# Decayed linear attention, RMS norm, sigmoid gate and top-8 router gate

A Trainium2 kernel in raw Bass, and a series of changes to it. Each change is traced through the code, then its result is given.

The kernel runs 32 steps; each step projects one pair of heads for one of four batches, and odd and even steps alternate between two batches. `build` appends closures to five lists in `prog`, one per engine, and a step calls `point` at eight places, A to H, to mix in weight splitting, layer norm, the router and the closing normalisation. The matmuls built by `mm3` work on high and low F32R halves (such as `XH`/`XL`, `WH`/`WL`, `GH`/`GL`), and PE writes the eight PSUM banks PB, PS, PT, PO, PY and PM. Order between engines comes only from counted semaphores: `then_inc` raises a count, and `wait` appends a `wait_ge` unless that engine has already awaited as much. PM is shared by many stages, and `pm_free` makes PE wait for the last recorded reader before each reuse.

## The inputs

The reference program's inputs, by name, type and shape:

~~~text
L0_attn_hidden_states: float32 [4, 512, 512]
L0_attn_slope_rate: float32 [16, 1, 1]
L0_attn_w_qkv: float32 [6144, 512]
L0_attn_w_gate: float32 [2048, 512]
L0_attn_w_out: float32 [512, 2048]
L0_attn_norm_w: float32 [2048]
L0_ffn_router_weight: float32 [64, 512]
L0_ffn_router_bias: float32 [64]
L0_ffn_expert_bias: float32 [64, 512]
~~~

## The kernel

This version passes the check below.

~~~python
from contextlib import ExitStack
import concourse.bass as bass
from concourse import mybir
F32 = mybir.dt.float32
F32R = mybir.dt.float32r
ALU = mybir.AluOpType
ACT = mybir.ActivationFunctionType
AX = mybir.AxisListType
NB = 4
T = 512
H = 512
NH = 16
HD = 128
NE = 64
C = 128
NPAIR = NH // 2
STEPS = 2 * NPAIR * 2
LN_EPS = 1e-5
RMS_EPS = 1e-6
NA = 4
WARM = 14
def build(nc, x, wp, nw, slope, rw, rb, eb, out):
    def half(j):
        return j // 16
    def pair(j):
        return (j % 16) // 2
    def bl(j):
        return j % 2
    def batch(j):
        return 2 * half(j) + bl(j)
    def load(j):
        return j // 2
    with ExitStack() as ctx:
        def sb(name, shape, dt=F32):
            return ctx.enter_context(nc.sbuf_tensor(name, shape, dt))
        def pb(name):
            return ctx.enter_context(nc.psum_tensor(name, [128, 512], F32))
        def sem(name):
            return ctx.enter_context(nc.semaphore(name))
        XH = sb("XH", [128, 2, 4, T], F32R)
        XL = sb("XL", [128, 2, 4, T], F32R)
        WH = sb("WH", [128, 4, 1024], F32R)
        WL = sb("WL", [128, 4, 1024], F32R)
        OH = sb("OH", [128, 1024], F32R)
        OL = sb("OL", [128, 1024], F32R)
        STG = sb("STG", [128, 3, 1024])
        Y = sb("Y", [128, 2, 4, H])
        Q = sb("Q", [128, 2, T])
        K = sb("K", [128, 2, T])
        G = sb("G", [128, 2, T])
        V = sb("V", [128, 2, 4, 2 * HD])
        P = sb("P", [128, T])
        QD = sb("QD", [128, 3 * C])
        KD = sb("KD", [128, 3 * C])
        KV = sb("KV", [128, 3 * C])
        GF = sb("GF", [128, T])
        GH = sb("GH", [128, 2, T], F32R)
        GL = sb("GL", [128, 2, T], F32R)
        O2 = sb("O2", [128, T])
        SS = sb("SS", [128, 2, T])
        D = sb("D", [128, NH, C])
        QE = sb("QE", [128, NH, C])
        XG = sb("XG", [128, 3, 4, H])
        XF = sb("XF", [128, 2, H])
        RW = sb("RW", [128, 4, NE])
        RH = sb("RH", [128, 4, 128], F32R)
        RL = sb("RL", [128, 4, 128], F32R)
        RB = sb("RB", [NE, 1])
        EB = sb("EB", [NE, H])
        LG = sb("LG", [NE, T])
        WT = sb("WT", [NE, T])
        L = sb("L", [128, 4, NE])
        SC = sb("SC", [128, 4, NE])
        RP = sb("RP", [128, 4, NE])
        M8 = sb("M8", [128, 4, 8])
        mx = sb("mx", [128, 4])
        zs = sb("zs", [128, 4])
        rz = sb("rz", [128, 4])
        sw = sb("sw", [128, 4])
        ident = sb("ident", [128, 128])
        ones = sb("ones", [128, 128])
        half_ = sb("half_", [128, 4])
        ix = sb("ix", [128, C])
        iq = sb("iq", [128, C])
        ik = sb("ik", [128, 1])
        NW = sb("NW", [128, NH])
        SL = sb("SL", [128, NH])
        NS = sb("NS", [128, NH])
        KE = sb("KE", [128, NH])
        BE = sb("BE", [128, NH])
        st6 = sb("st6", [128, 4, 6])
        mv = sb("mv", [128, 4, 2])
        ve = sb("ve", [128, 4])
        rs = sb("rs", [128, 4])
        sv = sb("sv", [128, 4])
        rr = sb("rr", [128, 4])
        PB = [pb("PB0"), pb("PB1")]
        PS = pb("PS")
        PT = pb("PT")
        PO = pb("PO")
        PY = [pb("PY0"), pb("PY1")]
        PM = pb("PM")
        s_x = [sem(f"s_x{i}") for i in range(4)]
        s_xf = [sem(f"s_xf{i}") for i in range(2)]
        s_stg = [sem(f"s_stg{i}") for i in range(3)]
        s_sl = sem("s_sl")
        s_nw = sem("s_nw")
        s_rw = sem("s_rw")
        s_rb = sem("s_rb")
        s_eb = sem("s_eb")
        s_out = [sem(f"s_out{i}") for i in range(2)]
        s_dc = sem("s_dc")
        s_pc = sem("s_pc")
        s_ac = sem("s_ac")
        s_id = sem("s_id")
        s_ix = sem("s_ix")
        s_da = sem("s_da")
        s_de = sem("s_de")
        s_D = sem("s_D")
        s_ns = sem("s_ns")
        s_wu = sem("s_wu")
        s_qe = sem("s_qe")
        s_ke = sem("s_ke")
        s_ve = sem("s_ve")
        s_rs = sem("s_rs")
        s_xn = sem("s_xn")
        s_xt = sem("s_xt")
        s_xh = sem("s_xh")
        s_xl = sem("s_xl")
        s_r = sem("s_r")
        s_lg = sem("s_lg")
        s_lb = sem("s_lb")
        s_lt = sem("s_lt")
        s_lm = sem("s_lm")
        s_le = sem("s_le")
        s_w = sem("s_w")
        s_wt = sem("s_wt")
        s_wc = sem("s_wc")
        s_f = sem("s_f")
        s_fa = sem("s_fa")
        s_fg = sem("s_fg")
        s_p = sem("s_p")
        s_e = sem("s_e")
        s_s = sem("s_s")
        s_t = sem("s_t")
        s_kd = sem("s_kd")
        s_u = sem("s_u")
        s_kv = sem("s_kv")
        s_pm = sem("s_pm")
        s_qd = sem("s_qd")
        s_o = sem("s_o")
        s_g = sem("s_g")
        s_gh = sem("s_gh")
        s_gl = sem("s_gl")
        s_sq = sem("s_sq")
        s_ss = sem("s_ss")
        s_wh = sem("s_wh")
        s_wl = sem("s_wl")
        s_wha = sem("s_wha")
        s_wld = sem("s_wld")
        s_y = sem("s_y")
        s_ya = sem("s_ya")
        s_sm = sem("s_sm")
        s_sv = sem("s_sv")
        s_rr = sem("s_rr")
        s_fy = sem("s_fy")
        s_fo = sem("s_fo")
        s_fd = sem("s_fd")
        s_gt = sem("s_gt")
        s_xe = sem("s_xe")
        s_z = sem("s_z")
        prog = {e: [] for e in ("pe", "act", "dve", "pool", "sp")}
        waited = {e: {} for e in prog}
        def do(e, f):
            prog[e].append(f)
        def wait(e, s, v):
            if v > waited[e].get(s.name, 0):
                waited[e][s.name] = v
                prog[e].append(lambda eng: eng.wait_ge(s, v))
        own = {"dve": [s_dc, 0], "pool": [s_pc, 0], "act": [s_ac, 0]}
        def chain(e, f):
            o = own[e]
            o[1] += 1
            do(e, lambda eng: f(eng).then_inc(o[0], 1))
            wait(e, o[0], o[1])
        def mm3(eng, o, ah, al, bh, bl_, first, last):
            eng.matmul(o, ah, bh, start=first, stop=False)
            eng.matmul(o, ah, bl_, start=False, stop=False)
            return eng.matmul(o, al, bh, start=False, stop=last)
        def f32(ap):
            return ap.bitcast(F32)
        def small_loads():
            do("sp", lambda e: e.dma_start(NW[:, :], nw).then_inc(s_nw, 16))
            do("sp", lambda e: e.dma_start(RW[:, :, :], rw).then_inc(s_rw, 16))
            do("sp", lambda e: e.dma_start(RB[:, :], rb).then_inc(s_rb, 16))
            do("sp", lambda e: e.dma_start(EB[:, :], eb).then_inc(s_eb, 16))
        def keep_warm(n):
            def pe(e):
                for _ in range(n):
                    e.matmul(PT[:, 0:128], O2[:, 0:128], O2[:, 0:128], start=True, stop=True)
            do("pe", pe)
        def warm_up():
            do("dve", lambda e: e.memset(O2[:, 0:129], 0.0).then_inc(s_wu, 1))
            wait("act", s_wu, 1)
            do("act", lambda e: e.activation(O2[:, 128:129], O2[:, 128:129], ACT.Exp))
            wait("pe", s_wu, 1)
            keep_warm(WARM)
        def constants():
            do("pool", lambda e: e.iota(ix[:, :], [[1, C]], base=0, channel_multiplier=-1,
                                        allow_small_or_imprecise_dtypes=True).then_inc(s_pc, 1))
            do("pool", lambda e: e.memset(ident[:, :], 0.0).then_inc(s_pc, 1))
            own["pool"][1] += 2
            wait("pool", s_pc, 2)
            do("pool", lambda e: e.tensor_scalar(ix[:, :], ix[:, :], 0.0, None, ALU.max).then_inc(s_ix, 1))
            do("pool", lambda e: e.affine_select(out=ident[:, :], in_=ident[:, :], compare_op=ALU.not_equal,
                                                 fill=1.0, base=0, pattern=[[-1, 128]],
                                                 channel_multiplier=1).then_inc(s_id, 1))
            do("pool", lambda e: e.iota(ik[:, :], [[0, 1]], base=C - 1, channel_multiplier=-1,
                                        allow_small_or_imprecise_dtypes=True).then_inc(s_ix, 1))
            do("pool", lambda e: e.iota(iq[:, :], [[1, C]], base=1, channel_multiplier=0,
                                        allow_small_or_imprecise_dtypes=True).then_inc(s_ix, 1))
            do("pool", lambda e: e.memset(half_[:, :], -0.5).then_inc(s_pc, 1))
            own["pool"][1] += 1
            do("pool", lambda e: e.memset(ones[:, :], 1.0).then_inc(s_id, 1))
            do("pool", lambda e: e.memset(SS[:, 0, :], 0.0).then_inc(s_z, 1))
            do("pool", lambda e: e.memset(SS[:, 1, :], 0.0).then_inc(s_z, 1))
            do("pool", lambda e: e.memset(f32(RH[:, :, :]), 0.0).then_inc(s_id, 1))
            do("pool", lambda e: e.memset(f32(RL[:, :, :]), 0.0).then_inc(s_id, 1))
            wait("dve", s_sl, 16)
            do("dve", lambda e: e.tensor_scalar(NS[:, :], SL[:, :], -1.0, None, ALU.mult).then_inc(s_ns, 1))
        def decays():
            wait("act", s_ns, 1)
            wait("act", s_ix, 3)
            for h in range(NA):
                do("act", lambda e, h=h: e.activation(D[:, h, :], ix[:, :], ACT.Exp, scale=NS[:, h:h + 1])
                   .then_inc(s_de, 1))
            for h in range(NA):
                do("act", lambda e, h=h: e.activation(QE[:, h, :], iq[:, :], ACT.Exp, scale=NS[:, h:h + 1])
                   .then_inc(s_qe, 1))
            do("act", lambda e: e.activation(KE[:, :], NS[:, :], ACT.Exp, scale=ik[:, 0:1]).then_inc(s_ke, 1))
            do("act", lambda e: e.activation(BE[:, :], NS[:, :], ACT.Exp, scale=float(C)).then_inc(s_ke, 1))
        def causal(a, b, n):
            wait("pool", s_de, n)
            do("pool", lambda e: e.affine_select(out=D[:, a:b, :], in_=D[:, a:b, :], compare_op=ALU.is_ge,
                                                 fill=0.0, base=0, pattern=[[0, b - a], [1, C]],
                                                 channel_multiplier=-1).then_inc(s_D, 1))
        def decay_args(dst, src):
            wait("dve", s_ix, 3)
            n = NH - NA
            do("dve", lambda e: e.tensor_tensor(
                dst[:, NA:, :], src[:, :].unsqueeze(1).to_broadcast([128, n, C]),
                NS[:, NA:].unsqueeze(2).to_broadcast([128, n, C]), ALU.mult).then_inc(s_da, 1))
        def decays_d():
            wait("act", s_da, 1)
            do("act", lambda e: e.activation(D[:, NA:, :], D[:, NA:, :], ACT.Exp).then_inc(s_de, 1))
            causal(NA, NH, NA + 1)
        def decays_q():
            wait("act", s_da, 2)
            do("act", lambda e: e.activation(QE[:, NA:, :], QE[:, NA:, :], ACT.Exp).then_inc(s_qe, 1))
        def router_parts():
            wait("dve", s_rw, 16)
            wait("dve", s_id, 4)
            chain("dve", lambda e: e.tensor_copy(RH[:, :, 0:NE], RW[:, :, :]))
            do("dve", lambda e: e.tensor_tensor(RL[:, :, 0:NE], RW[:, :, :], f32(RH[:, :, 0:NE]),
                                                ALU.subtract).then_inc(s_r, 1))
        hi_done, lo_done = {}, {}
        parts = {("dve", "h"): [s_wh, 0], ("act", "h"): [s_wha, 0],
                 ("pool", "l"): [s_wl, 0], ("dve", "l"): [s_wld, 0]}
        def w_load(n):
            g, c = divmod(n, 5)
            if n >= 3:
                for d in lo_done[n - 3]:
                    wait("sp", *d)
            do("sp", lambda e: e.dma_start(STG[:, n % 3, :], wp[g % NPAIR, c]).then_inc(s_stg[n % 3], 16))
        def w_ready(e, n):
            wait(e, *hi_done[n])
            for d in lo_done[n]:
                wait(e, *d)
        def w_high(n, en="dve"):
            g, c = divmod(n, 5)
            src = STG[:, n % 3, :]
            wait(en, s_stg[n % 3], 16 * (n // 3 + 1))
            hi = WH[:, c, :] if c < 4 else OH[:, :]
            if g:
                j = 2 * g - 1
                if c < 4:
                    wait(en, s_p, 8 * j + 2 * c + 2)
                else:
                    wait(en, s_y, 4 * (j + 1))
            if c == 4:
                wait(en, s_nw, 16)
                p = g % NPAIR
                for r in range(2):
                    part = STG[:, n % 3, r * 512:(r + 1) * 512]
                    chain(en, lambda e, part=part, r=r: e.tensor_scalar(
                        part, part, NW[:, 2 * p + r:2 * p + r + 1], None, ALU.mult))
            d = parts[en, "h"]
            d[1] += 1
            hi_done[n] = tuple(d)
            if en == "act":
                do(en, lambda e: e.activation(hi, src, ACT.Copy).then_inc(s_wha, 1))
            else:
                do(en, lambda e: e.tensor_copy(hi, src).then_inc(s_wh, 1))
        def w_low(n, cuts=(("pool", 0, 1024),)):
            c = n % 5
            hi, lo = (WH[:, c, :], WL[:, c, :]) if c < 4 else (OH[:, :], OL[:, :])
            lo_done.setdefault(n, [])
            for en, a, b in cuts:
                wait(en, *hi_done[n])
                d = parts[en, "l"]
                d[1] += 1
                lo_done[n].append(tuple(d))
                do(en, lambda e, a=a, b=b, d=d: e.tensor_tensor(
                    lo[:, a:b], STG[:, n % 3, a:b], f32(hi[:, a:b]), ALU.subtract).then_inc(d[0], 1))
            if cuts[-1][2] == 1024 and n + 3 < 5 * 16:
                w_load(n + 3)
        def w_split(n):
            w_high(n)
            w_low(n)
        def x_load(b, ts=range(4)):
            if b == 3:
                wait("sp", s_fy, ts[0] + 1)
            for t in ts:
                do("sp", lambda e, t=t: e.dma_start(XG[:, b % 3, t, :], x[b, t * 128:(t + 1) * 128, :])
                   .then_inc(s_x[t], 16))
        nrm = [0]
        def stats(b, t0=0, t1=4):
            ts = range(t0, t1)
            nrm[0] += 1
            k = nrm[0]
            for t in ts:
                wait("dve", s_x[t], 16 * (b + 1))
                do("dve", lambda e, t=t: e.bn_stats(st6[:, t, :], XG[:, b % 3, t, :]).then_inc(s_dc, 1))
                own["dve"][1] += 1
            wait("dve", s_dc, own["dve"][1])
            for t in ts:
                do("dve", lambda e, t=t: e.bn_aggr(mv[:, t, :], st6[:, t, :]).then_inc(s_dc, 1))
                own["dve"][1] += 1
            wait("dve", s_dc, own["dve"][1])
            do("dve", lambda e: e.tensor_scalar(ve[:, t0:t1], mv[:, t0:t1, 1], LN_EPS, None, ALU.add)
               .then_inc(s_ve, 1))
            wait("pool", s_pc, 3)
            wait("pool", s_ve, k)
            do("pool", lambda e: e.tensor_tensor(rs[:, t0:t1], ve[:, t0:t1], half_[:, t0:t1], ALU.pow)
               .then_inc(s_rs, 1))
            for t in ts:
                stats_at[4 * b + t] = k
        stats_at = {}
        def norm(b, t):
            wait("dve", s_rs, stats_at[4 * b + t])
            xt = XG[:, b % 3, t, :]
            do("dve", lambda e: e.tensor_scalar(
                xt, xt, mv[:, t, 0:1], rs[:, t:t + 1], ALU.subtract, ALU.mult).then_inc(s_xn, 1))
        pm_read = [None]
        def pm_free():
            if pm_read[0] is not None:
                wait("pe", *pm_read[0])
        def turn(b, t, bank):
            n = 4 * b + t + 1
            wait("pe", s_id, 1)
            wait("pe", s_xn, n)
            if bank is PM:
                pm_free()
                pm_read[0] = (s_xl, n)
            def pe(e):
                for a in range(4):
                    i = e.transpose(bank[:, a * 128:(a + 1) * 128],
                                    XG[:, b % 3, t, a * 128:(a + 1) * 128], ident[:, :])
                i.then_inc(s_xt, 1)
            do("pe", pe)
            src = bank[:, :].rearrange("p (a n) -> p a n", a=4)
            dh = XH[:, b % 2, :, t * 128:(t + 1) * 128]
            wait("act", s_xt, n)
            do("act", lambda e: e.activation(dh, src, ACT.Copy).then_inc(s_xh, 1))
        def turn_low(b, t, bank):
            n = 4 * b + t + 1
            src = bank[:, :].rearrange("p (a n) -> p a n", a=4)
            dh = XH[:, b % 2, :, t * 128:(t + 1) * 128]
            dl = XL[:, b % 2, :, t * 128:(t + 1) * 128]
            wait("dve", s_xh, n)
            do("dve", lambda e: e.tensor_tensor(dl, src, f32(dh), ALU.subtract).then_inc(s_xl, 1))
        def ffn_logits(b):
            wait("pe", s_r, 1)
            wait("pe", s_xl, 4 * b + 4)
            pm_free()
            pm_read[0] = (s_lb, b + 1)
            def pe(e):
                for a in range(4):
                    i = mm3(e, PM[:, :], RH[:, a, :], RL[:, a, :], XH[:, b % 2, a, :], XL[:, b % 2, a, :],
                            a == 0, a == 3)
                i.then_inc(s_lg, 1)
            do("pe", pe)
            wait("act", s_lg, b + 1)
            wait("act", s_rb, 16)
            do("act", lambda e: e.activation(LG[:, :], PM[0:NE, :], ACT.Identity, bias=RB[:, 0:1])
               .then_inc(s_lb, 1))
        def ffn_top(b):
            wait("pe", s_lb, b + 1)
            pm_free()
            pm_read[0] = (s_lm, b + 1)
            def pe(e):
                for t in range(4):
                    i = e.transpose(PM[:, t * NE:(t + 1) * NE], LG[:, t * 128:(t + 1) * 128],
                                    ident[0:NE, 0:NE])
                i.then_inc(s_lt, 1)
            do("pe", pe)
            src = PM[:, 0:4 * NE].rearrange("p (t e) -> p t e", t=4)
            wait("dve", s_lt, b + 1)
            chain("dve", lambda e: e.tensor_reduce(mx[:, :], src, AX.X, ALU.max))
            do("dve", lambda e: e.tensor_tensor(L[:, :, :], src, mx[:, :].unsqueeze(2).to_broadcast([128, 4, NE]),
                                                ALU.subtract).then_inc(s_lm, 1))
            wait("act", s_lm, b + 1)
            do("act", lambda e: e.activation(L[:, :, :], L[:, :, :], ACT.Exp).then_inc(s_le, 1))
            wait("dve", s_le, b + 1)
            chain("dve", lambda e: e.tensor_reduce(zs[:, :], L[:, :, :], AX.X, ALU.add))
            chain("dve", lambda e: e.reciprocal(rz[:, :], zs[:, :]))
            chain("dve", lambda e: e.tensor_tensor(SC[:, :, :], L[:, :, :],
                                                   rz[:, :].unsqueeze(2).to_broadcast([128, 4, NE]), ALU.mult))
            for t in range(4):
                do("dve", lambda e, t=t: e.max(M8[:, t, :], SC[:, t, :]).then_inc(s_dc, 1))
                own["dve"][1] += 1
            wait("dve", s_dc, own["dve"][1])
            for t in range(4):
                do("dve", lambda e, t=t: e.match_replace(RP[:, t, :], M8[:, t, :], SC[:, t, :], 0.0)
                   .then_inc(s_dc, 1))
                own["dve"][1] += 1
            chain("dve", lambda e: e.tensor_reduce(sw[:, :], M8[:, :, :], AX.X, ALU.add))
            do("dve", lambda e: e.tensor_tensor(SC[:, :, :], SC[:, :, :], RP[:, :, :], ALU.subtract)
               .then_inc(s_w, 1))
        def ffn_turn(b):
            wait("pe", s_w, b + 1)
            pm_free()
            pm_read[0] = (s_wc, b + 1)
            def pe(e):
                for t in range(4):
                    i = e.transpose(PM[0:NE, t * 128:(t + 1) * 128], SC[:, t, :], ident[:, :])
                i.then_inc(s_wt, 1)
            do("pe", pe)
            wait("act", s_wt, b + 1)
            do("act", lambda e: e.activation(WT[:, :], PM[0:NE, :], ACT.Copy).then_inc(s_wc, 1))
        def ffn_out(b, t):
            n = 4 * b + t + 1
            wait("pe", s_wc, b + 1)
            wait("pe", s_eb, 16)
            pm_free()
            pm_read[0] = (s_fa, n)
            do("pe", lambda e: e.matmul(PM[:, :], WT[:, t * 128:(t + 1) * 128], EB[:, :], start=True, stop=True)
               .then_inc(s_f, 1))
            xt = XG[:, b % 3, t, :]
            wait("dve", s_f, n)
            do("dve", lambda e: e.scalar_tensor_tensor(xt, xt, sw[:, t:t + 1], PM[:, :], ALU.mult, ALU.add)
               .then_inc(s_fa, 1))
            wait("act", s_fa, n)
            do("act", lambda e: e.activation(xt, xt, ACT.Silu).then_inc(s_fg, 1))
        def project(j, k, between=None):
            n = 8 * j + k
            b = batch(j)
            bank = PB[n % 2]
            w_ready("pe", 5 * load(j) + k // 2)
            wait("pe", s_e, n - 1)
            xh, xl = XH[:, bl(j)], XL[:, bl(j)]
            if k < 2:
                for tt in range(2):
                    t = 2 * k + tt
                    wait("pe", s_xl, 4 * b + t + 1)
                    def pe(e, t=t, tt=tt):
                        for a in range(4):
                            s = slice(t * 128, (t + 1) * 128)
                            o = slice(a * 256, (a + 1) * 256)
                            i = mm3(e, bank[:, tt * 256:(tt + 1) * 256], xh[:, a, s], xl[:, a, s],
                                    WH[:, 0, o], WL[:, 0, o], a == 0, a == 3)
                        if tt:
                            i.then_inc(s_p, 1)
                    do("pe", pe)
                    if between and not tt:
                        between()
            else:
                def pe(e):
                    for a in range(4):
                        s = slice((k % 2) * 512 + a * 128, (k % 2) * 512 + (a + 1) * 128)
                        i = mm3(e, bank[:, :], WH[:, k // 2, s], WL[:, k // 2, s], xh[:, a, :], xl[:, a, :],
                                a == 0, a == 3)
                    i.then_inc(s_p, 1)
                do("pe", pe)
            wait("act", s_p, n + 1)
            r = int(k in (4, 5, 7))
            i = 2 * (j - 1) + r
            func = ACT.Silu
            if k in (2, 4):
                dst = Q[:, r, :]
                wait("act", s_s, i + 1)
                wait("act", s_qd, i + 1)
            elif k in (3, 5):
                dst = K[:, r, :]
                wait("act", s_t, i + 1)
            elif k < 2:
                dst = V[:, j % 2, 2 * k:2 * k + 2, :]
                wait("act", s_o, 2 * j - 2)
            else:
                dst = G[:, r, :]
                func = ACT.Sigmoid
                wait("act", s_g, i + 1)
            src = bank[:, :].rearrange("p (a n) -> p a n", a=2) if k < 2 else bank[:, :]
            do("act", lambda e: e.activation(dst, src, func).then_inc(s_e, 1))
        def head(i):
            j, r = divmod(i, 2)
            return j, r, 2 * pair(j) + r
        def scores(i):
            j, r, h = head(i)
            wait("pe", s_e, 8 * j + 2 * r + 4)
            wait("pe", s_pm, i)
            def pe(e):
                for c in range(4):
                    s = slice(c * C, (c + 1) * C)
                    m = e.matmul(PS[:, s], K[:, r, s], Q[:, r, s], start=True, stop=True)
                m.then_inc(s_s, 1)
            do("pe", pe)
            wait("pe", s_kv, 3 * i)
            wait("pe", s_id, 1)
            def pe2(e):
                for c in range(3):
                    s = slice(c * C, (c + 1) * C)
                    m = e.transpose(PT[:, s], K[:, r, s], ident[:, :])
                m.then_inc(s_t, 1)
            do("pe", pe2)
            wait("dve", s_s, i + 1)
            wait("dve", s_D, 1 if h < NA else 2)
            do("dve", lambda e: e.tensor_tensor(
                P[:, :].rearrange("p (c m) -> p c m", c=4), PS[:, :].rearrange("p (c m) -> p c m", c=4),
                D[:, h, :].unsqueeze(1).to_broadcast([128, 4, C]), ALU.mult).then_inc(s_pm, 1))
            wait("act", s_t, i + 1)
            wait("act", s_ke, 1)
            do("act", lambda e: e.activation(KD[:, :], PT[:, 0:3 * C], ACT.Copy, scale=KE[:, h:h + 1])
               .then_inc(s_kd, 1))
        def queries(i):
            j, r, h = head(i)
            wait("pool", s_e, 8 * j + 2 * r + 3)
            wait("pool", s_o, i)
            wait("pool", s_qe, min(h + 1, NA + 1))
            do("pool", lambda e: e.tensor_tensor(
                QD[:, :].rearrange("p (c m) -> p c m", c=3),
                Q[:, r, C:4 * C].rearrange("p (c m) -> p c m", c=3),
                QE[:, h, :].unsqueeze(1).to_broadcast([128, 3, C]), ALU.mult).then_inc(s_qd, 1))
        def states(i):
            j, r, h = head(i)
            wait("pe", s_kd, i + 1)
            wait("pe", s_e, 8 * j + 2)
            def pe(e):
                for c in range(3):
                    s = slice(c * C, (c + 1) * C)
                    m = e.matmul(PT[:, s], KD[:, s], V[:, j % 2, c, r * HD:(r + 1) * HD], start=True, stop=True)
                m.then_inc(s_u, 1)
            do("pe", pe)
            wait("dve", s_u, i + 1)
            wait("dve", s_ke, 2)
            do("dve", lambda e: e.tensor_copy(KV[:, 0:C], PT[:, 0:C]).then_inc(s_kv, 1))
            for c in (1, 2):
                wait("dve", s_kv, 3 * i + c)
                do("dve", lambda e, c=c: e.scalar_tensor_tensor(
                    KV[:, c * C:(c + 1) * C], KV[:, (c - 1) * C:c * C], BE[:, h:h + 1],
                    PT[:, c * C:(c + 1) * C], ALU.mult, ALU.add).then_inc(s_kv, 1))
        def outputs_pe(i):
            j, r, h = head(i)
            wait("pe", s_pm, i + 1)
            wait("pe", s_kv, 3 * i + 3)
            wait("pe", s_qd, i + 1)
            wait("pe", s_sq, i)
            def pe(e):
                for c in range(4):
                    s = slice(c * C, (c + 1) * C)
                    m = e.matmul(PO[:, s], V[:, j % 2, c, r * HD:(r + 1) * HD], P[:, s],
                                 start=True, stop=(c == 0))
                    if c:
                        u = slice((c - 1) * C, c * C)
                        m = e.matmul(PO[:, s], KV[:, u], QD[:, u], start=False, stop=True)
                m.then_inc(s_o, 1)
            do("pe", pe)
        def outputs(i):
            j, r, h = head(i)
            outputs_pe(i)
            wait("dve", s_o, i + 1)
            wait("dve", s_e, 8 * j + 7 + r)
            wait("dve", s_y, 4 * j)
            do("dve", lambda e: e.tensor_tensor(GF[:, :], PO[:, :], G[:, r, :], ALU.mult).then_inc(s_g, 1))
            wait("dve", s_g, i + 1)
            do("dve", lambda e: e.tensor_copy(GH[:, r, :], GF[:, :]).then_inc(s_gh, 1))
            wait("dve", s_gh, i + 1)
            do("dve", lambda e: e.tensor_tensor(GL[:, r, :], GF[:, :], f32(GH[:, r, :]), ALU.subtract)
               .then_inc(s_gl, 1))
            wait("act", s_g, i + 1)
            wait("act", s_ss, i)
            do("act", lambda e: e.activation(O2[:, :], PO[:, :], ACT.Square).then_inc(s_sq, 1))
            wait("pool", s_sq, i + 1)
            wait("pool", s_z, 2 + max(0, batch(j) - 1))
            wait("pool", s_ss, i)
            do("pool", lambda e: e.tensor_tensor(SS[:, bl(j), :], SS[:, bl(j), :], O2[:, :], ALU.add)
               .then_inc(s_ss, 1))
        def ypart(j, t):
            n = 4 * j + t + 1
            bank = PY[n % 2]
            wait("pe", s_gl, 2 * j + 2)
            w_ready("pe", 5 * load(j) + 4)
            wait("pe", s_ya, n - 2)
            def pe(e):
                s = slice(t * 128, (t + 1) * 128)
                for r in range(2):
                    o = slice(r * 512, (r + 1) * 512)
                    i = mm3(e, bank[:, :], GH[:, r, s], GL[:, r, s], OH[:, o], OL[:, o], r == 0, r == 1)
                i.then_inc(s_y, 1)
            do("pe", pe)
            dst = Y[:, bl(j), t, :]
            wait("dve", s_y, n)
            if pair(j) == 0:
                do("dve", lambda e: e.tensor_copy(dst, bank[:, :]).then_inc(s_ya, 1))
            else:
                wait("dve", s_ya, n - 8)
                do("dve", lambda e: e.tensor_tensor(dst, dst, bank[:, :], ALU.add).then_inc(s_ya, 1))
        LJ, LI = STEPS - 1, 2 * STEPS - 1
        def rms_sums(bank, src, done):
            def pe(e):
                for t in range(4):
                    i = e.matmul(bank[:, t * 128:(t + 1) * 128], src[:, t * 128:(t + 1) * 128], ones[:, :],
                                 start=True, stop=True)
                i.then_inc(done, 1)
            do("pe", pe)
            return bank[:, :].rearrange("p (t n) -> p t n", t=4)[:, :, 0]
        def rms_factor(j, sums, s, v):
            b = batch(j)
            wait("dve", s, v)
            do("dve", lambda e: e.tensor_scalar(sv[:, :], sums, 1.0 / (NH * HD), RMS_EPS,
                                                ALU.mult, ALU.add).then_inc(s_sv, 1))
            wait("pool", s_sv, b + 1 if j < LJ else NB + 2)
            do("pool", lambda e: e.tensor_tensor(rr[:, :], sv[:, :], half_[:, :], ALU.pow).then_inc(s_rr, 1))
        def rms(j):
            b = batch(j)
            wait("pe", s_ss, 2 * j + 2)
            wait("pe", s_id, 2)
            pm_free()
            pm_read[0] = (s_sv, b + 1)
            rms_factor(j, rms_sums(PM, SS[:, bl(j), :], s_sm), s_sm, b + 1)
            if b < 2:
                do("pool", lambda e: e.memset(SS[:, bl(j), :], 0.0).then_inc(s_z, 1))
        def xf_load(m):
            b, t = divmod(m, 4)
            if m >= 2:
                wait("sp", s_out[m % 2], 16 * (m // 2))
            do("sp", lambda e: e.dma_start(XF[:, m % 2, :], x[b, t * 128:(t + 1) * 128, :])
               .then_inc(s_xf[m % 2], 16))
        def final(j, t):
            b = batch(j)
            m = 4 * b + t
            y = Y[:, bl(j), t, :]
            f = XF[:, m % 2, :]
            wait("dve", s_rr, b + 1)
            wait("dve", s_fg, m + 1)
            wait("dve", s_ya, 4 * j + t + 1)
            do("dve", lambda e: e.scalar_tensor_tensor(y, y, rr[:, t:t + 1], XG[:, b % 3, t, :],
                                                       ALU.mult, ALU.mult).then_inc(s_fy, 1))
            wait("pool", s_fy, m + 1)
            wait("pool", s_xf[m % 2], 16 * (m // 2 + 1))
            do("pool", lambda e: e.tensor_tensor(f, f, y, ALU.add).then_inc(s_fo, 1))
            wait("sp", s_fo, m + 1)
            do("sp", lambda e: e.dma_start(out[b, t * 128:(t + 1) * 128, :], f)
               .then_inc(s_out[m % 2], 16))
            if m + 2 < 4 * (NB - 1):
                xf_load(m + 2)
        tail_bank = [PY[0], PY[1], PB[0], PB[1]]
        def tail_x(t):
            return STG[:, (77 + t // 2) % 3, (t % 2) * 512:(t % 2 + 1) * 512]
        def tail_loads():
            for n in (77, 78):
                for d in lo_done[n]:
                    wait("sp", *d)
            for t in range(4):
                do("sp", lambda e, t=t: e.dma_start(tail_x(t), x[NB - 1, t * 128:(t + 1) * 128, :])
                   .then_inc(s_xe, 16))
        def tail_y(r, t):
            o = slice(r * 512, (r + 1) * 512)
            s = slice(t * 128, (t + 1) * 128)
            if r:
                wait("pe", s_gt, t // 2 + 1)
            else:
                wait("pe", s_gl, LI)
                w_ready("pe", 79)
                if t < 2:
                    wait("pe", s_ya, 4 * LJ)
                else:
                    wait("pe", s_e, 8 * STEPS)
            def pe(e):
                i = mm3(e, tail_bank[t][:, :], GH[:, r, s], GL[:, r, s], OH[:, o], OL[:, o], r == 0, r == 1)
                if r:
                    i.then_inc(s_y, 1)
            do("pe", pe)
        def tail_gate():
            j, r, h = head(LI)
            wait("dve", s_o, LI + 1)
            wait("dve", s_e, 8 * j + 7 + r)
            wait("dve", s_y, 4 * j)
            hs = [slice(0, 256), slice(256, 512)]
            for s in hs:
                do("dve", lambda e, s=s: e.tensor_tensor(GF[:, s], PO[:, s], G[:, r, s], ALU.mult)
                   .then_inc(s_g, 1))
            wait("act", s_g, LI + 2)
            wait("act", s_ss, LI)
            do("act", lambda e: e.activation(O2[:, :], PO[:, :], ACT.Square).then_inc(s_sq, 1))
            for k, s in enumerate(hs):
                wait("dve", s_g, LI + 1 + k)
                do("dve", lambda e, s=s: e.tensor_copy(GH[:, r, s], GF[:, s]).then_inc(s_gh, 1))
            for k, s in enumerate(hs):
                wait("dve", s_gh, LI + 1 + k)
                do("dve", lambda e, s=s: e.tensor_tensor(GL[:, r, s], GF[:, s], f32(GH[:, r, s]), ALU.subtract)
                   .then_inc(s_gt, 1))
        def tail_final(t):
            b = NB - 1
            y = Y[:, bl(LJ), t, :]
            f = tail_x(t)
            wait("dve", s_y, 4 * LJ + t + 1)
            wait("dve", s_ya, 4 * LJ)
            do("dve", lambda e: e.tensor_tensor(y, y, tail_bank[t][:, :], ALU.add).then_inc(s_ya, 1))
            wait("dve", s_ya, 4 * LJ + t + 1)
            wait("dve", s_rr, NB)
            wait("dve", s_fg, 4 * NB)
            do("dve", lambda e: e.scalar_tensor_tensor(y, y, rr[:, t:t + 1], XG[:, b % 3, t, :],
                                                       ALU.mult, ALU.mult).then_inc(s_fy, 1))
            en, done, k = ("pool", s_fo, 4 * b + t + 1) if t < 3 else ("dve", s_fd, 1)
            wait(en, s_fy, 4 * b + t + 1)
            wait(en, s_xe, 16 * 4)
            do(en, lambda e: e.tensor_tensor(f, f, y, ALU.add).then_inc(done, 1))
            wait("sp", done, k)
            do("sp", lambda e: e.dma_start(out[b, t * 128:(t + 1) * 128, :], f)
               .then_inc(s_out[t % 2], 16))
        def tail():
            states(LI)
            tail_y(0, 0)
            tail_y(0, 1)
            outputs_pe(LI)
            tail_gate()
            wait("pe", s_ss, LI)
            pm_free()
            most = rms_sums(PM, SS[:, bl(LJ), :], s_sm)
            tail_y(0, 2)
            wait("pe", s_sq, LI + 1)
            rest = rms_sums(PS, O2[:, :], s_sm)
            tail_y(0, 3)
            wait("dve", s_sm, NB)
            do("dve", lambda e: e.tensor_copy(ve[:, :], most).then_inc(s_sv, 1))
            wait("dve", s_sm, NB + 1)
            wait("dve", s_sv, NB)
            do("dve", lambda e: e.tensor_tensor(ve[:, :], ve[:, :], rest, ALU.add).then_inc(s_sv, 1))
            rms_factor(LJ, ve[:, :], s_sv, NB + 1)
            for t in range(4):
                tail_y(1, t)
                tail_final(t)
        do("sp", lambda e: e.dma_start(SL[:, :], slope.partition_broadcast(128)).then_inc(s_sl, 16))
        x_load(0, [0])
        w_load(0)
        x_load(0, [1, 2, 3])
        w_load(1)
        w_load(2)
        small_loads()
        warm_up()
        constants()
        decays()
        banks = [PM, PY[0], PY[1], PO]
        stats(0, 0, 1)
        w_high(0, "act")
        norm(0, 0)
        turn(0, 0, banks[0])
        keep_warm(8)
        w_low(0, (("pool", 0, 512),))
        stats(0, 1, 2)
        w_low(0, (("dve", 512, 1024),))
        turn_low(0, 0, banks[0])
        norm(0, 1)
        turn(0, 1, banks[1])
        stats(0, 2, 3)
        turn_low(0, 1, banks[1])
        w_high(1, "act")
        norm(0, 2)
        project(0, 0, lambda: turn(0, 2, banks[2]))
        stats(0, 3, 4)
        turn_low(0, 2, banks[2])
        norm(0, 3)
        turn(0, 3, banks[3])
        turn_low(0, 3, banks[3])
        w_low(1)
        project(0, 1)
        causal(0, NA, NA)
        x_load(1)
        extra = {}
        def at(j, point, f, *a):
            extra.setdefault((j, point), []).append((f, a))
        for b, j in ((0, 2), (1, 4), (2, 18), (3, 20)):
            at(j, "A", ffn_logits, b)
            at(j, "C", ffn_top, b)
            at(j, "F", ffn_turn, b)
            at(j, "G", ffn_out, b, 0)
            at(j, "H", ffn_out, b, 1)
            at(j + 1, "A", ffn_out, b, 2)
            at(j + 1, "B", ffn_out, b, 3)
        for g in range(16):
            if g == 0:
                at(0, "A", w_split, 2)
                at(0, "A", w_split, 3)
                at(0, "B", w_split, 4)
            else:
                j = 2 * g - 1
                at(j, "C", w_split, 5 * g)
                at(j, "E", w_split, 5 * g + 1)
                at(j, "G", w_split, 5 * g + 2)
                at(j + 1, "A", w_split, 5 * g + 3)
                at(j + 1, "G", w_split, 5 * g + 4)
        def stages(b, load_at, stats_at, norm_at, turn_at):
            if load_at:
                at(*load_at, x_load, b)
            for p, (t0, t1) in stats_at:
                at(*p, stats, b, t0, t1)
            for t in range(4):
                at(*norm_at[t], norm, b, t)
            for t in range(4):
                at(*turn_at[t], turn, b, t, PM)
                at(*turn_at[t], turn_low, b, t, PM)
        stages(1, None, [((0, "C"), (0, 4))], [(0, "C")] * 4, [(0, p) for p in "EFGH"])
        stages(2, (8, "A"), [((10, "A"), (0, 2)), ((10, "C"), (2, 4))], [(11, p) for p in "ABCD"],
               [(15, p) for p in "ABCD"])
        stages(3, None, [((16, "A"), (0, 2)), ((16, "B"), (2, 4))], [(16, "C")] * 2 + [(16, "D")] * 2,
               [(16, p) for p in "EFGH"])
        at(0, "E", decay_args, D, ix)
        at(0, "H", decays_d)
        at(1, "A", decay_args, QE, iq)
        at(1, "H", decays_q)
        for jl, ps in ((14, "FFGG"), (15, "FGHA"), (30, "FGHH")):
            at(jl + 1, "E", rms, jl)
            for t, p in enumerate(ps):
                jf = jl + 1 + (p == "A")
                at(jf, p, final, jl, t)
                if jl == 14:
                    at(jf, p, x_load, 3, [t])
        at(31, "E", tail_loads)
        at(0, "E", router_parts)
        at(6, "A", xf_load, 0)
        at(6, "A", xf_load, 1)
        def point(j, p):
            for f, a in extra.get((j, p), ()):
                f(*a)
        def yparts(j, ts):
            if j < 0:
                return
            for t in ts:
                ypart(j, t)
        for j in range(STEPS):
            i0, i1 = 2 * j, 2 * j - 1
            if j:
                project(j, 0)
                scores(i1)
            point(j, "A")
            if j:
                project(j, 1)
                states(i1)
            point(j, "B")
            project(j, 2)
            if j:
                outputs(i1)
            queries(i0)
            point(j, "C")
            project(j, 3)
            point(j, "D")
            project(j, 4)
            yparts(j - 1, (0, 1))
            scores(i0)
            point(j, "E")
            project(j, 5)
            yparts(j - 1, (2, 3))
            states(i0)
            point(j, "F")
            project(j, 6)
            outputs(i0)
            if j == STEPS - 1:
                queries(i0 + 1)
                scores(i0 + 1)
            point(j, "G")
            project(j, 7)
            if j < STEPS - 1:
                queries(i0 + 1)
            point(j, "H")
        tail()
        for s in s_out:
            wait("sp", s, 16 * 8)
        with nc.Block() as block:
            @block.tensor
            def _(eng):
                for f in prog["pe"]:
                    f(eng)
            @block.scalar
            def _(eng):
                for f in prog["act"]:
                    f(eng)
            @block.vector
            def _(eng):
                for f in prog["dve"]:
                    f(eng)
            @block.gpsimd
            def _(eng):
                for f in prog["pool"]:
                    f(eng)
            @block.sync
            def _(eng):
                for f in prog["sp"]:
                    f(eng)
def layout(a):
    import numpy as np
    def tiles(w):
        return w.T.reshape(4, 128, w.shape[0]).transpose(1, 0, 2).reshape(128, -1)
    qkv, gate, wo = (np.asarray(a[f"L0_attn_w_{n}"]) for n in ("qkv", "gate", "out"))
    heads = qkv.reshape(NH, 3, HD, H)
    wp = np.empty((NPAIR, 5, 128, 1024), qkv.dtype)
    for p in range(NPAIR):
        h0, h1 = 2 * p, 2 * p + 1
        wp[p, 0] = tiles(np.concatenate([heads[h0, 2], heads[h1, 2]], 0))
        wp[p, 1] = np.concatenate([tiles(heads[h0, 0]), tiles(heads[h0, 1])], 1)
        wp[p, 2] = np.concatenate([tiles(heads[h1, 0]), tiles(heads[h1, 1])], 1)
        wp[p, 3] = np.concatenate([tiles(gate[h * HD:(h + 1) * HD]) for h in (h0, h1)], 1)
        wp[p, 4] = np.concatenate([wo[:, h * HD:(h + 1) * HD].T for h in (h0, h1)], 1)
    return {
        "x": np.asarray(a["L0_attn_hidden_states"]),
        "wp": wp,
        "nw": np.asarray(a["L0_attn_norm_w"]).reshape(NH, HD).T,
        "slope": np.asarray(a["L0_attn_slope_rate"]).reshape(NH),
        "rw": np.asarray(a["L0_ffn_router_weight"]).T.reshape(4, 128, NE).transpose(1, 0, 2),
        "rb": np.asarray(a["L0_ffn_router_bias"]).reshape(NE, 1),
        "eb": np.asarray(a["L0_ffn_expert_bias"]),
    }
def kernel(**inputs):
    import numpy as np
    import concourse.bacc as bacc
    from concourse.bass_utils import run_bass_kernel_spmd
    nc = bacc.Bacc("TRN2", target_bir_lowering=False, num_devices=1)
    arrays, args = {}, []
    for name, a in layout(inputs).items():
        arrays[f"in_{name}"] = a = np.ascontiguousarray(a)
        args.append(nc.dram_tensor(f"in_{name}", a.shape, mybir.dt.from_np(a.dtype), kind="ExternalInput").ap())
    out = nc.dram_tensor("out_0", (NB, T, H), F32, kind="ExternalOutput").ap()
    build(nc, *args, out)
    r = run_bass_kernel_spmd(nc, [arrays], core_ids=[0])
    return r.results[0]["out_0"]
~~~

## The check

Each version is built for the chip and then run in the instruction-level simulator with its race detector on. The run must end, and the outputs must be finite and agree with the reference within bounds. A version can fail by a data race (a PSUM bank conflict among them), a semaphore race, a deadlock, NaN or inf, wrong values, a read of memory that it has not written, or a refusal by the build. The simulator fills memory that was never written with NaN and refuses most reads of bytes that still belong to an earlier tile.

## Change 1, to the kernel above

~~~diff
--- before.py
+++ after.py
@@ -437,14 +437,14 @@
                 i.then_inc(s_wt, 1)
             do("pe", pe)
             wait("act", s_wt, b + 1)
-            do("act", lambda e: e.activation(WT[:, :], PM[0:NE, :], ACT.Copy).then_inc(s_wc, 1))
+            do("act", lambda e: e.activation(LG[:, :], PM[0:NE, :], ACT.Copy).then_inc(s_wc, 1))
         def ffn_out(b, t):
             n = 4 * b + t + 1
             wait("pe", s_wc, b + 1)
             wait("pe", s_eb, 16)
             pm_free()
             pm_read[0] = (s_fa, n)
-            do("pe", lambda e: e.matmul(PM[:, :], WT[:, t * 128:(t + 1) * 128], EB[:, :], start=True, stop=True)
+            do("pe", lambda e: e.matmul(PM[:, :], LG[:, t * 128:(t + 1) * 128], EB[:, :], start=True, stop=True)
                .then_inc(s_f, 1))
             xt = XG[:, b % 3, t, :]
             wait("dve", s_f, n)
~~~

The change makes ffn_turn write its transposed weights into LG instead of WT, and ffn_out read its stationary operand from LG. Two things are to be checked: whether ffn_turn's write of LG comes after the ffn_top transposes that read the logits there, and whether the next batch's ffn_logits writes LG only after the last ffn_out matmul of the batch before has read it.

`ffn_top(b)` reads LG with four PE transposes, the last of which raises `s_lt` to b + 1. The Trainium skill's page "TensorE: Matmul & The Clock Gate" states that matmuls complete in program order, so the count covers all four. DVE waits for it before the subtract that raises `s_lm`, and ACT runs `wait("act", s_lm, b + 1)` before its Exp. The new write of LG stands later in ACT's stream, behind `wait("act", s_wt, b + 1)`, so the logits have been read before they are replaced.

`ffn_out(b, t)` reads LG after `wait("pe", s_wc, b + 1)`, a count that this write raises. Its matmul raises `s_f`, DVE waits for that and raises `s_fa`, and ACT waits for `s_fa` before the Silu. For t = 3 that ACT wait, at 4b + 4, falls at point B of steps 3, 5 and 19. The next `ffn_logits` comes at point A of steps 4, 18 and 20. ACT is the only writer of LG, and it is past the last read each time.

Verdict: it passes the check.

Result: the version passed the check.

## Change 2, to the kernel above

This one passes the check and is taken as given; a later change starts from it.

~~~diff
--- before.py
+++ after.py
@@ -351,6 +351,8 @@
             xt = XG[:, b % 3, t, :]
             do("dve", lambda e: e.tensor_scalar(
                 xt, xt, mv[:, t, 0:1], rs[:, t:t + 1], ALU.subtract, ALU.mult).then_inc(s_xn, 1))
+        pt_head = [0]
+        pt_read = [None]
         pm_read = [None]
         def pm_free():
             if pm_read[0] is not None:
@@ -362,6 +364,9 @@
             if bank is PM:
                 pm_free()
                 pm_read[0] = (s_xl, n)
+            if bank is PT and pt_head[0]:
+                wait("pe", s_kv, 3 * pt_head[0])
+                pt_read[0] = (s_xl, n)
             def pe(e):
                 for a in range(4):
                     i = e.transpose(bank[:, a * 128:(a + 1) * 128],
~~~

## Change 3, on top of change 2

~~~diff
--- before.py
+++ after.py
@@ -61,14 +61,13 @@
         D = sb("D", [128, NH, C])
         QE = sb("QE", [128, NH, C])
         XG = sb("XG", [128, 3, 4, H])
-        XF = sb("XF", [128, 2, H])
+        XF = sb("XF", [128, 4, H])
         RW = sb("RW", [128, 4, NE])
         RH = sb("RH", [128, 4, 128], F32R)
         RL = sb("RL", [128, 4, 128], F32R)
         RB = sb("RB", [NE, 1])
         EB = sb("EB", [NE, H])
         LG = sb("LG", [NE, T])
-        WT = sb("WT", [NE, T])
         L = sb("L", [128, 4, NE])
         SC = sb("SC", [128, 4, NE])
         RP = sb("RP", [128, 4, NE])
@@ -101,14 +100,14 @@
         PY = [pb("PY0"), pb("PY1")]
         PM = pb("PM")
         s_x = [sem(f"s_x{i}") for i in range(4)]
-        s_xf = [sem(f"s_xf{i}") for i in range(2)]
+        s_xf = [sem(f"s_xf{i}") for i in range(4)]
         s_stg = [sem(f"s_stg{i}") for i in range(3)]
         s_sl = sem("s_sl")
         s_nw = sem("s_nw")
         s_rw = sem("s_rw")
         s_rb = sem("s_rb")
         s_eb = sem("s_eb")
-        s_out = [sem(f"s_out{i}") for i in range(2)]
+        s_out = [sem(f"s_out{i}") for i in range(4)]
         s_dc = sem("s_dc")
         s_pc = sem("s_pc")
         s_ac = sem("s_ac")
@@ -442,14 +441,14 @@
                 i.then_inc(s_wt, 1)
             do("pe", pe)
             wait("act", s_wt, b + 1)
-            do("act", lambda e: e.activation(WT[:, :], PM[0:NE, :], ACT.Copy).then_inc(s_wc, 1))
+            do("act", lambda e: e.activation(LG[:, :], PM[0:NE, :], ACT.Copy).then_inc(s_wc, 1))
         def ffn_out(b, t):
             n = 4 * b + t + 1
             wait("pe", s_wc, b + 1)
             wait("pe", s_eb, 16)
             pm_free()
             pm_read[0] = (s_fa, n)
-            do("pe", lambda e: e.matmul(PM[:, :], WT[:, t * 128:(t + 1) * 128], EB[:, :], start=True, stop=True)
+            do("pe", lambda e: e.matmul(PM[:, :], LG[:, t * 128:(t + 1) * 128], EB[:, :], start=True, stop=True)
                .then_inc(s_f, 1))
             xt = XG[:, b % 3, t, :]
             wait("dve", s_f, n)
@@ -655,20 +654,20 @@
             b = batch(j)
             m = 4 * b + t
             y = Y[:, bl(j), t, :]
-            f = XF[:, m % 2, :]
+            f = XF[:, t, :]
             wait("dve", s_rr, b + 1)
             wait("dve", s_fg, m + 1)
             wait("dve", s_ya, 4 * j + t + 1)
             do("dve", lambda e: e.scalar_tensor_tensor(y, y, rr[:, t:t + 1], XG[:, b % 3, t, :],
                                                        ALU.mult, ALU.mult).then_inc(s_fy, 1))
             wait("pool", s_fy, m + 1)
-            wait("pool", s_xf[m % 2], 16 * (m // 2 + 1))
+            wait("pool", s_xf[t], 16 * (b + 1))
             do("pool", lambda e: e.tensor_tensor(f, f, y, ALU.add).then_inc(s_fo, 1))
-            wait("sp", s_fo, m + 1)
-            do("sp", lambda e: e.dma_start(out[b, t * 128:(t + 1) * 128, :], f)
-               .then_inc(s_out[m % 2], 16))
-            if m + 2 < 4 * (NB - 1):
-                xf_load(m + 2)
+        def store(j, t):
+            b = batch(j)
+            wait("sp", s_fo, 4 * b + t + 1)
+            do("sp", lambda e: e.dma_start(out[b, t * 128:(t + 1) * 128, :], XF[:, t, :])
+               .then_inc(s_out[t], 16))
         tail_bank = [PY[0], PY[1], PB[0], PB[1]]
         def tail_x(t):
             return STG[:, (77 + t // 2) % 3, (t % 2) * 512:(t % 2 + 1) * 512]
@@ -733,7 +732,7 @@
             do(en, lambda e: e.tensor_tensor(f, f, y, ALU.add).then_inc(done, 1))
             wait("sp", done, k)
             do("sp", lambda e: e.dma_start(out[b, t * 128:(t + 1) * 128, :], f)
-               .then_inc(s_out[t % 2], 16))
+               .then_inc(s_out[t], 16))
         def tail():
             states(LI)
             tail_y(0, 0)
@@ -823,28 +822,32 @@
             for t in range(4):
                 at(*norm_at[t], norm, b, t)
             for t in range(4):
-                at(*turn_at[t], turn, b, t, PM)
-                at(*turn_at[t], turn_low, b, t, PM)
-        stages(1, None, [((0, "C"), (0, 4))], [(0, "C")] * 4, [(0, p) for p in "EFGH"])
+                bank = PT if t == 3 and b != 2 else PM
+                at(*turn_at[t], turn, b, t, bank)
+                at(*turn_at[t], turn_low, b, t, bank)
+        stages(1, None, [((0, "C"), (0, 4))], [(0, "C")] * 4, [(0, p) for p in "EFGG"])
         stages(2, (8, "A"), [((10, "A"), (0, 2)), ((10, "C"), (2, 4))], [(11, p) for p in "ABCD"],
-               [(15, p) for p in "ABCD"])
+               [(15, p) for p in "ABCE"])
         stages(3, None, [((16, "A"), (0, 2)), ((16, "B"), (2, 4))], [(16, "C")] * 2 + [(16, "D")] * 2,
-               [(16, p) for p in "EFGH"])
+               [(16, p) for p in "EFGG"])
         at(0, "E", decay_args, D, ix)
         at(0, "H", decays_d)
         at(1, "A", decay_args, QE, iq)
         at(1, "H", decays_q)
         for jl, ps in ((14, "FFGG"), (15, "FGHA"), (30, "FGHH")):
-            at(jl + 1, "E", rms, jl)
+            at(jl + 1, "D", rms, jl)
             for t, p in enumerate(ps):
                 jf = jl + 1 + (p == "A")
                 at(jf, p, final, jl, t)
                 if jl == 14:
                     at(jf, p, x_load, 3, [t])
+            for t in range(4):
+                at(jl + 1 + (ps[-1] == "A"), "HHB"[(14, 15, 30).index(jl)] if jl < 30 else "H", store, jl, t)
         at(31, "E", tail_loads)
         at(0, "E", router_parts)
         at(6, "A", xf_load, 0)
-        at(6, "A", xf_load, 1)
+        at(16, "D", xf_load, 1)
+        at(20, "D", xf_load, 2)
         def point(j, p):
             for f, a in extra.get((j, p), ()):
                 f(*a)
@@ -890,7 +893,7 @@
             point(j, "H")
         tail()
         for s in s_out:
-            wait("sp", s, 16 * 8)
+            wait("sp", s, 16 * NB)
         with nc.Block() as block:
             @block.tensor
             def _(eng):
~~~

The change widens XF to four slots, reuses LG for WT, splits store from final, moves rms and sends some turn calls to PT. Two things are to be checked: whether the xf_load calls fill each XF slot and raise each s_xf[t] to the count final awaits, and whether scores writes PT only after turn and turn_low have finished reading it.

`xf_load(m)` keeps its body: it fills `XF[:, m % 2, :]` and raises `s_xf[m % 2]`. The calls pass 0, 1 and 2, the last two at steps 16 and 20, so slots 2 and 3 stay empty. In step 15 Pool's `final(14, 1)` waits for `s_xf[1]` >= 16, which step 16's call raises; ahead of that call SP's list holds `store(14, 1)`, which waits for `s_fo` >= 2 from the same final. That circle stops Pool in step 15.

PT is met first, in step 1. `turn(1, 3, PT)` at point G of step 0 raises `s_xt` to 8; ACT copies PT into XH, then `turn_low` reads PT and raises `s_xl` to 8. `scores(1)` is the next writer. `pt_head[0]` stays 0, and on `s_kv`, `s_xl` and `s_e` PE has waited only for 3, 6 and 7; the latest ACT instruction behind any of PE's waits, the one from `project(0, 6)` that raises `s_e` to 7, precedes the copy. PE's K transposes are unordered against ACT's read of the bank, the collision on the Trainium skill's page "PSUM — Partial Sum Buffer".

Verdict: it fails with a data race.

Result: the version failed with a data race.

~~~text
PsumBankConflict: PSUM bank conflict (core 0): PE WRITE(PT) and the earlier Activation READ(PT) both use PSUM bank 3, partitions 0-31, and nothing orders them: the earlier instruction is Activation instruction #30 and engine PE is only synchronized with Activation instructions through #27. Two engines may not access one 2048-byte PSUM bank within the same 32-partition quadrant at the same time, reads included and whether or not their bytes overlap (here partitions 0-127 on Activation and 0-127 on PE): the bank is one single-ported RAM per partition and the hardware does not arbitrate. On trn2 the NEFF runs to completion and NRT reports TRAINIUM_NC_ERROR_TYPE_PSUM_COLLISION (NRT_EXEC_COMPLETED_WITH_ERR, code 1004), a colliding read can return corrupted data and a colliding Activation or DVE write is mostly dropped; measured for every pairing of a PE write, an Activation read or write and a DVE read or write in one block, clean across quadrants and across banks. Order the two with a semaphore wait, or put them on different banks. (neuron-cc's scheduler fences such pairs, in a pass concourse does not run; Tile serializes the accesses to each PSUM bank.)
[cut]
~~~

## Change 4, to the kernel above

~~~diff
--- before.py
+++ after.py
@@ -823,19 +823,18 @@
         stages(1, None, [((0, "C"), (0, 4))], [(0, "C")] * 4, [(0, p) for p in "EFGH"])
         stages(2, (8, "A"), [((10, "A"), (0, 2)), ((10, "C"), (2, 4))], [(11, p) for p in "ABCD"],
                [(15, p) for p in "ABCD"])
-        stages(3, None, [((16, "A"), (0, 2)), ((16, "B"), (2, 4))], [(16, "C")] * 2 + [(16, "D")] * 2,
+        stages(3, None, [((16, "C"), (0, 2)), ((16, "D"), (2, 4))], [(16, "D")] * 2 + [(16, "E")] * 2,
                [(16, p) for p in "EFGH"])
         at(0, "E", decay_args, D, ix)
         at(0, "H", decays_d)
         at(1, "A", decay_args, QE, iq)
         at(1, "H", decays_q)
-        for jl, ps in ((14, "FFGG"), (15, "FGHA"), (30, "FGHH")):
+        for jl in (14, 15, 30):
             at(jl + 1, "E", rms, jl)
-            for t, p in enumerate(ps):
-                jf = jl + 1 + (p == "A")
-                at(jf, p, final, jl, t)
+            for t, p in enumerate("FGHA"):
+                at(jl + 1 + (t == 3 and jl < 30), p if jl < 30 or t < 3 else "H", final, jl, t)
                 if jl == 14:
-                    at(jf, p, x_load, 3, [t])
+                    at(jl + 1 + (t == 3), p, x_load, 3, [t])
         at(31, "E", tail_loads)
         at(0, "E", router_parts)
         at(6, "A", xf_load, 0)
~~~

The change moves batch 3's stats and norm calls to later points and spreads batch 0's final calls, with their x_load, over four points. Two things are to be checked: whether each tile of batch 3 is loaded, measured and normalised in that order before its turn, and whether rr and Y[:, 0, 3, :] keep batch 0's values until the last final has read them.

`final(14, t)` and `x_load(3, [t])` stand at points F, G, H of step 15 and A of step 16 for t = 0 to 3. Each load waits for `s_fy` >= t + 1, so tile t of XG slot 0 is refilled after batch 0's final has read it. In step 16 `stats` runs at C for tiles 0 and 1 and at D for 2 and 3, waiting for `s_x[t]` >= 64, the fourth load. The norms at D and E wait for `s_rs` 8 and 9, are listed ahead of `turn(3, 0)`, and each turn waits for `s_xn` >= 13 + t. The order holds for every tile.

Pool next writes rr in `rms(15)` at (16, E). At (16, A) Pool already waited for `s_fy` >= 4, after DVE's last read of rr. Pool's add there reads `Y[:, 0, 3, :]` and raises `s_fo` to 4. SP awaits that before it issues `x_load(3, [3])`, and DVE awaits that load at (16, D). `ypart(16, 3)` overwrites the Y tile on DVE only in step 17.

Verdict: it passes the check.

Result: the version passed the check.
